# A change to a kernel

A Trainium2 kernel in raw Bass. Each change is traced through the code before it is run; then its result is given, and at the end why.

## The inputs

From the reference program:

~~~python
kernel_name = 'mk_adj_resnorm_d1_adj_256_c81e37'
~~~

The reference program's inputs, by name, type and shape:

~~~text
x: float32 [8192, 256]
adj: int32 [8192, 8192]
L0_gnn_W: float32 [256, 256]
L0_gnn_a_src: float32 [256, 1]
L0_gnn_a_dst: float32 [256, 1]
L0_gnn_W_bcdt: float32 [256, 384]
L0_gnn_b_bcdt: float32 [384]
L0_gnn_abp_w: float32 [128, 256]
L0_gnn_abp_b: float32 [256]
L0_gnn_cp_w: float32 [128, 1]
L0_gnn_cp_b: float32 [1]
L0_gnn_W_hz: float32 [256, 1024]
L0_gnn_b_hz: float32 [1024]
L0_gnn_out_w: float32 [512, 256]
L0_gnn_out_b: float32 [256]
L0_gnn_fe1_w: float32 [256, 512]
L0_gnn_fe1_b: float32 [512]
L0_gnn_fe_ln_g: float32 [512]
L0_gnn_fe_ln_b: float32 [512]
L0_gnn_fe2_w: float32 [512, 256]
L0_gnn_fe2_b: float32 [256]
L0_gnn_A: float32 [128]
L0_gnn_D: float32 [1]
L0_gnn_g1_w: float32 [512, 512]
L0_gnn_g1_b: float32 [512]
L0_gnn_g_ln_g: float32 [512]
L0_gnn_g_ln_b: float32 [512]
L0_gnn_g2_w: float32 [512, 256]
L0_gnn_g2_b: float32 [256]
L0_gnn_ln_g: float32 [256]
L0_gnn_ln_b: float32 [256]
~~~

## The kernel

This version passes the check below. Parts that the changes do not touch are left out, as marked.

~~~python
from contextlib import ExitStack
import concourse.bass as bass
from concourse import mybir
F32 = mybir.dt.float32
F32R = mybir.dt.float32r
BF16 = mybir.dt.bfloat16
I32 = mybir.dt.int32
ALU = mybir.AluOpType
ACT = mybir.ActivationFunctionType
AX = mybir.AxisListType
RED = bass.bass_isa.ReduceOp
P = 128
# ... lines 13 to 15 left out
STRIPS = 4
# ... lines 17 to 19 left out
    N, F = x.shape
    TILES = N // P
    GROUPS = N // ROWS
    FK = F // P
# ... lines 24 to 34 left out
            ident=sb("ident", [P, P]), identb=sb("identb", [P, P], BF16),
# ... lines 36 to 48 left out
def project(nc, dims, x, w, keep, wh_rows, r_row, dsh_row):
    F, TILES, FK, FE = dims["F"], dims["TILES"], dims["FK"], dims["FE"]
    SLOTS = 2
    ident, identb, s_all, d_all = keep["ident"], keep["identb"], keep["s"], keep["d"]
    q_all, f_all, ext, flag, whsum = keep["q"], keep["f"], keep["ext"], keep["flag"], keep["whsum"]
    with ExitStack() as ctx:
# ... lines 55 to 64 left out
        wh = sb("wh", [P, SLOTS, FE])
# ... lines 66 to 69 left out
        bias = sb("bias", [P, 2])
# ... lines 71 to 75 left out
        ps_w = ctx.enter_context(nc.psum_tensor("ps_w", [P, SLOTS, 512], F32))
# ... lines 77 to 106 left out
                def store(i, k):
                    sp.wait_ge(wh_ready, i * SLOTS + k + 1 + SLOTS)
                    sp.dma_start(wh_rows[bass.ds((i * SLOTS + k) * P, P), :], wh[:, k, :]).then_inc(wh_stored[k], 16)
# ... lines 110 to 219 left out
def attend(nc, dims, adj, keep, wh_rows, att_rows, r_row, dsh_row):
    F, TILES, GROUPS, FE, NCH = (dims[k] for k in ("F", "TILES", "GROUPS", "FE", "NCH"))
# ... lines 222 to 226 left out
    identb, ident = keep["identb"], keep["ident"]
    q_all, f_all, flag = keep["q"], keep["f"], keep["flag"]
    with ExitStack() as ctx:
        def sb(name, shape, dt=F32):
            return ctx.enter_context(nc.sbuf_tensor(name, shape, dt))
# ... lines 232 to 244 left out
        acc = ctx.enter_context(nc.psum_tensor("acc", [P, STRIPS, 512], F32))
        turned = ctx.enter_context(nc.psum_tensor("turned", [P, CHUNK, 1024], BF16))
# ... lines 247 to 265 left out
        with nc.Block() as block:
# ... lines 267 to 309 left out
            def _(pe):
                def turn(n, m, k):
                    if k == 0:
                        pe.wait_ge(mask_ready, n + 1)
                    pe.wait_ge(q_made, n * CHUNK + k + 1)
                    for s in range(STRIPS):
                        last = nc.tensor.transpose(turned[:, k, s * P:(s + 1) * P], mask[:, m, s, k * P:(k + 1) * P], identb[:, :])
                    last.then_inc(turn_done, 1)
                def products(n, c, g, k, first=False, final=False):
# ... lines 319 to 330 left out
                    for s in range(STRIPS):
                        cols = slice(s * P, (s + 1) * P)
                        last = nc.tensor.matmul(acc[:, s, 0:FE], q_lo[:, k, cols], g_hi[:, bass.ds(j, 1), :].rearrange("p a f -> p (a f)"),
# ... lines 334 to 385 left out
            def _(act):
# ... lines 387 to 400 left out
                def body(base, g_out=None):
                    for k in range(BODY):
                        high_part(base + k, k)
                        if g_out is not None and k == 3:
                            evacuate(g_out)
# ... lines 406 to 422 left out
def split_parts(nc, dims, keep, wh_rows, g_hi, g_lo, adj_sb):
    TILES, FE = dims["TILES"], dims["FE"]
    f_all = keep["f"]
    SLOTS, PER = 2, 4
    with ExitStack() as ctx:
# ... lines 428 to 438 left out
        with nc.Block() as block:
# ... lines 440 to 448 left out
            def _(act):
                with act.Fori(0, STEPS) as i:
                    for k in range(SLOTS):
                        act.wait_ge(rows_in[k], i * 16 + 16)
                        for t in range(PER):
                            tile = i * (SLOTS * PER) + (k * PER + t)
                            nc.scalar.activation(g_hi[:, bass.ds(tile, 1), :].rearrange("p a f -> p (a f)"), slot(k)[:, t, :], ACT.Copy,
                                                 scale=f_all[:, bass.ds(tile, 1)]).then_inc(hi_made, 1)
# ... lines 457 to 468 left out
def slow_path(nc, dims, adj, keep, wh_rows, att_rows, dsh_row, sem, sb, buf, acc, turned):
    F, TILES, FE = dims["F"], dims["TILES"], dims["FE"]
    W = CHUNK * P
    C = dims["N"] // W
    ident, s_all, ext = keep["ident"], keep["s"], keep["ext"]
# ... lines 474 to 479 left out
    mx = sb("sl_mx", [P, C])
    row = sb("sl_row", [P, 6])
    in1, in2, stored = sem("sl_in1"), sem("sl_in2"), sem("sl_stored")
# ... lines 483 to 486 left out
    turn, wt_done, prod = sem("sl_turn"), sem("sl_wt_done"), sem("sl_prod")
# ... lines 488 to 517 left out
    def tensor(pe):
        with pe.Fori(0, TILES) as t:
            with pe.Fori(0, C) as c:
                n = t * C + c
                pe.wait_ge(pick2, n + 1)
                for k in range(CHUNK):
                    last = nc.tensor.transpose(ps_t[:, k * P:(k + 1) * P], picked[:, k * P:(k + 1) * P], ident[:, :])
                last.then_inc(turn, 1)
                pe.wait_ge(wt_done, n + 1)
                for k in range(CHUNK):
                    last = nc.tensor.matmul(acc[:, 0, 0:FE], wt[:, k * P:(k + 1) * P], whc[:, k, :],
# ... lines 529 to 535 left out
    def vector(dve):
# ... lines 537 to 539 left out
        with dve.Fori(0, TILES) as t:
            with dve.Fori(0, C) as c:
                dve.wait_ge(in1, (t * C + c) * 32 + 32)
                neighbours(dsh, pick1, t * C + c + 1)
                nc.vector.tensor_reduce(mx[:, bass.ds(c, 1)], picked, AX.X, ALU.max).then_inc(max_done, 1)
            def step(i, ins):
                ins.then_inc(row_step, 1)
                dve.wait_ge(row_step, t * 6 + (i + 7))
# ... lines 548 to 555 left out
            dve.wait_ge(stored, t * 16 + 16)
            nc.vector.memset(total, 0.0).then_inc(zeroed, 1)
            with dve.Fori(0, C) as c:
                n = t * C + c
                dve.wait_ge(in2, n * 48 + 48)
                nc.vector.tensor_scalar(z, dsh, row[:, 0:1], row[:, 3:4], ALU.add, ALU.min).then_inc(z_done, 1)
                dve.wait_ge(z_done, n + 1)
                nc.vector.scalar_tensor_tensor(out=lz, in0=z, scalar=SLOPE, in1=z, op0=ALU.mult, op1=ALU.max).then_inc(lz_done, 1)
                dve.wait_ge(ex_done, n + 1)
                neighbours(ex, pick2, n + 1)
                dve.wait_ge(turn, n + 1)
# ... lines 567 to 570 left out
                nc.vector.tensor_tensor(total, total, acc[:, 0, 0:FE], ALU.add).then_inc(add_done, 1)
    return dict(sync=sync, pool=pool, tensor=tensor, scalar=scalar, vector=vector)
def fuse(nc, dims, x, w, keep, wh_rows, att_rows, out):
    F, TILES, GROUPS, FE, FK, N = (dims[k] for k in ("F", "TILES", "GROUPS", "FE", "FK", "N"))
    S = w["abp_w"].shape[0]
    DI = w["fe1_w"].shape[1]
    G1 = w["g1_w"].shape[1]
    ident, whsum = keep["ident"], keep["whsum"]
# ... lines 579 to 588 left out
    with ExitStack() as ctx:
        def sb(name, shape, dt=F32):
            return ctx.enter_context(nc.sbuf_tensor(name, shape, dt))
# ... lines 592 to 595 left out
        vec = {n: sb(n + "_bc", [P, w[n].shape[0]]) for n in spread}
        cpw = sb("cpw_bc", [P, S])
        cpb1 = sb("cpb1", [P, 1])
        d2 = sb("d2", [P, 1])
        half = sb("minus_half", [P, 1])
        prepare(nc, w, mats, bias_of, bias_at, NB, LO_ROW, hi, lo, brow, ones, vec, cpw, cpb1, d2, half)
        def rows(name, width, dt=F32):
            return sb(name, [P, STRIPS, width], dt)
        wh, xr, num = rows("wh_in", FE), rows("x_in", F), rows("att_in", FE)
        wht_hi, wht_lo = rows("wht_hi", F, F32R), rows("wht_lo", F, F32R)
        vt_hi, vt_lo = rows("vt_hi", DI, F32R), rows("vt_lo", DI, F32R)
        abt_hi, abt_lo = rows("abt_hi", S, F32R), rows("abt_lo", S, F32R)
        v, th = rows("v", DI), rows("th", DI)
        ab, e = rows("ab", S), rows("e", S)
        hs0 = rows("hs0", F)
        ha, hs, he, fused = rows("ha", F), rows("hs", F), rows("he", F), rows("fused", F)
        tg = rows("tg", F)
        cj = rows("cj", S)
        st = {n: rows("st_" + n, 6) for n in ("fe", "g", "f", "o")}
        mv = {n: rows("mv_" + n, 2) for n in ("fe", "g", "f", "o")}
        ve = {n: rows("ve_" + n, 3) for n in ("fe", "g", "f", "o")}
        sc = rows("sc", 8)
        ps = ctx.enter_context(nc.psum_tensor("ps", [P, 8, 512], F32))
        steps = ["in_wh", "in_x", "in_att",
# ... lines 620 to 623 left out
                 "t_g", "hi_g", "lo_g", "g2", "tg", "dl", "hh", "m", "f", "f_st", "f_mv", "f_ve", "f_rs", "f_nm", "f_xh", "f_g", "f_n", "y",
                 "o_st", "o_mv", "o_ve", "o_rs", "o_nm", "o_out", "settled", "stored"]
        dma_steps = ("in_wh", "in_x", "in_att", "stored")
        sems = {n: ctx.enter_context(nc.semaphore("fu_" + n)) for n in steps if n not in dma_steps}
        for n in dma_steps:
            for s in range(STRIPS):
                sems[n, s] = ctx.enter_context(nc.semaphore(f"fu_{n}{s}"))
        class Strip:
            def __init__(self, eng, g, s):
                self.eng, self.g, self.s = eng, g, s
            def need(self, *names):
                for n in names:
                    if n in dma_steps:
                        self.eng.wait_ge(sems[n, self.s], self.g * 16 + 32)
                    else:
                        self.eng.wait_ge(sems[n], self.g * STRIPS + (self.s + 1 + STRIPS))
            def free(self, *names):
                for n in names:
                    if n in dma_steps:
                        self.eng.wait_ge(sems[n, self.s], self.g * 16 + 16)
                    else:
                        self.eng.wait_ge(sems[n], self.g * STRIPS + (self.s + 1))
            def settle(self):
                self.eng.sem_inc(sems["settled"], 1)
            def done(self, name, ins):
                if name in dma_steps:
                    ins.then_inc(sems[name, self.s], 16)
                else:
                    ins.then_inc(sems[name], 1)
        with nc.Block() as block:
            @block.sync
            def _(sp):
                for n in steps:
                    if n in dma_steps:
                        for s in range(STRIPS):
                            sp.sem_inc(sems[n, s], 16)
                    else:
                        sp.sem_inc(sems[n], STRIPS)
        xg = x.rearrange("(g s p) f -> g s p f", s=STRIPS, p=P)
        whg = wh_rows.rearrange("(g s p) f -> g s p f", s=STRIPS, p=P)
        attg = att_rows.rearrange("(g s p) f -> g s p f", s=STRIPS, p=P)
        outg = out.rearrange("(g s p) f -> g s p f", s=STRIPS, p=P)
        with nc.Block() as block:
            @block.sync
            def _(sp):
                with sp.Fori(0, GROUPS) as g:
                    for s in range(STRIPS):
                        k = Strip(sp, g, s)
                        k.free("hs0", "t_wh")
                        k.done("in_wh", sp.dma_start(wh[:, s, :], whg[bass.ds(g, 1), s].rearrange("g p f -> (g p) f")))
                    for s in range(STRIPS):
                        k = Strip(sp, g, s)
                        k.free("hn", "wr")
                        k.done("in_att", sp.dma_start(num[:, s, :], attg[bass.ds(g, 1), s].rearrange("g p f -> (g p) f")))
                    for s in range(STRIPS):
# ... lines 679 to 698 stand in the diff
                        nc.tensor.matmul(o, a_hi, hi[mat][:, i, c0:c1], start=False, stop=False)
# ... lines 700 to 819 stand in the diff
            def _(pool):
                def inverse_std(k, n):
                    k.need(n + "_mv")
                    k.settle()
                    k.done(n + "_ve", nc.gpsimd.tensor_scalar(ve[n][:, k.s, 0:1], mv[n][:, k.s, 1:2], EPS, None, ALU.add))
                    k.need(n + "_ve")
                    k.done(n + "_rs", nc.gpsimd.tensor_tensor(ve[n][:, k.s, 1:2], ve[n][:, k.s, 0:1], half[:, :], ALU.pow))
                    k.need(n + "_rs")
# ... lines 828 to 954 stand in the diff
    with ExitStack() as ctx:
        def sb(name, shape, dt=F32):
            return ctx.enter_context(nc.sbuf_tensor(name, shape, dt))
        def sem(name):
            return ctx.enter_context(nc.semaphore(name))
        raw = sb("raw", [P, SLOTS, WIDE])
        braw = sb("braw", [LO_ROW + 1, NB])
        bhi = sb("bhi", [LO_ROW + 1, NB], F32R)
        small = sb("small", [P, 2])
        araw = sb("araw", [LO_ROW + 1, cpw.shape[1]])
        raw_in = [sem(f"wp_raw_in{k}") for k in range(SLOTS)]
        vec_in = sem("wp_vec_in")
        bias_in = sem("wp_bias_in")
        cleared = sem("wp_cleared")
        hi_made = sem("wp_hi_made")
        lo_made = sem("wp_lo_made")
        bias_hi = sem("wp_bias_hi")
        summed = sem("wp_summed")
        done = sem("wp_done")
        S = cpw.shape[1]
        DT = bias_at["W_bcdt"] + 2 * S
        n_vec = len(vec) + 3
        n_bias = 2 * len(mats) + 2
        with nc.Block() as block:
            @block.sync
            def _(sp):
                for i, (n, (m, k, c)) in enumerate(mats.items()):
                    if i >= SLOTS:
                        sp.wait_ge(lo_made, i - SLOTS + 1)
                    sp.dma_start(raw[:, i % SLOTS, 0:k * c].rearrange("p (k c) -> p k c", k=k),
                                 m.rearrange("(k p) c -> p k c", p=P)).then_inc(raw_in[i % SLOTS], 16)
            @block.scalar
            def _(act):
# ... lines 988 to 994 left out
                for n, t in vec.items():
                    act.dma_start(t[:, :], w[n].partition_broadcast(P)).then_inc(vec_in, 16)
                act.dma_start(cpw[:, :], w["cp_w"].rearrange("s o -> (s o)").partition_broadcast(P)).then_inc(vec_in, 16)
                act.dma_start(small[:, 0:1], w["cp_b"].partition_broadcast(P)).then_inc(vec_in, 16)
                act.dma_start(small[:, 1:2], w["D"].partition_broadcast(P)).then_inc(vec_in, 16)
                for i, (n, (m, k, c)) in enumerate(mats.items()):
                    act.wait_ge(raw_in[i % SLOTS], 16 * (i // SLOTS + 1))
                    nc.scalar.copy(hi[n][:, :, :].rearrange("p k c -> p (k c)"), raw[:, i % SLOTS, 0:k * c]).then_inc(hi_made, 1)
                act.wait_ge(summed, 2)
                act.wait_ge(cleared, 1)
                nc.scalar.copy(brow[0:1, :], braw[0:1, :]).then_inc(bias_hi, 1)
                nc.scalar.copy(bhi[LO_ROW:LO_ROW + 1, :], braw[LO_ROW:LO_ROW + 1, :]).then_inc(bias_hi, 1)
# ... lines 1007 to 1011 left out
            def _(dve):
                nc.vector.memset(ones[:, :].bitcast(F32), 1.0).then_inc(done, 1)
                for i, (n, (m, k, c)) in enumerate(mats.items()):
                    dve.wait_ge(hi_made, i + 1)
                    nc.vector.tensor_tensor(lo[n][:, :, :].rearrange("p k c -> p (k c)"), raw[:, i % SLOTS, 0:k * c],
                                            hi[n][:, :, :].rearrange("p k c -> p (k c)").bitcast(F32), ALU.subtract).then_inc(lo_made, 1)
                dve.wait_ge(bias_in, 16 * n_bias)
                for r in (0, LO_ROW):
                    nc.vector.tensor_tensor(braw[r:r + 1, DT:DT + S], braw[r:r + 1, DT:DT + S], araw[r:r + 1, :], ALU.add).then_inc(summed, 1)
                dve.wait_ge(vec_in, 16 * n_vec)
                nc.vector.tensor_scalar(cpb1[:, :], small[:, 0:1], 1.0, None, ALU.add).then_inc(done, 1)
                nc.vector.tensor_scalar(d2[:, :], small[:, 1:2], 2.0, None, ALU.mult).then_inc(done, 1)
                dve.wait_ge(bias_hi, 2)
                nc.vector.tensor_tensor(brow[LO_ROW:LO_ROW + 1, :], braw[LO_ROW:LO_ROW + 1, :], bhi[LO_ROW:LO_ROW + 1, :].bitcast(F32),
                                        ALU.subtract).then_inc(done, 1)
# ... lines 1027 to 1044 left out
~~~

## The check

Each version is built for the chip and then run in the instruction-level simulator with its race detector on. The run must end, and the outputs must be finite and agree with the reference within bounds. A version can fail by a data race, a semaphore race, a deadlock, NaN or inf, wrong values, a read of memory that it has not written, or a refusal by the build. The simulator fills memory that was never written with NaN and refuses most reads of bytes that still belong to an earlier tile. The race detector takes semaphore waits and drains, with what follows from them, as order. Queue order serves between TensorE's matmuls and transposes, except in the row-tile case below; on another engine it does not order a compute instruction's write after an earlier compute instruction's read, whatever the distance. It also counts as data races, when nothing orders them, two engines on one PSUM bank and 32-partition quadrant, reads included; two matmuls from different row tiles of one tiling mode into one bank and quadrant; and two Pool instructions in which different Q7 cores both read or both write the same 16 partitions, the cores being counted from each operand's start partition. A wait on an engine's compute instruction covers its earlier compute instructions. Most reads of SBUF or PSUM bytes last written under another tensor's name are refused, padding included.

## Change 1, to the kernel above

~~~diff
--- before.py
+++ after.py
@@ -679,20 +679,22 @@
                         k = Strip(sp, g, s)
                         k.free("y")
                         k.done("in_x", sp.dma_start(xr[:, s, :], xg[bass.ds(g, 1), s].rearrange("g p f -> (g p) f")))
+            half_of = dict(t_wh=0, fe1=1, bc=0, t_fe=1, fe2=0, t_ab=1, abp=0, t_hs0=1, hz_h=0, hz_z=1, t_u=0, out=1,
+                           t_co=0, g1=1, t_g=0, g2=1)
+            def bank(name, k):
+                return ps[:, half_of[name] * STRIPS + k.s, :]
+            def blocks(t, k, n):
+                return [t[:, k.s, i * P:(i + 1) * P] for i in range(n)]
             @block.tensor
             def _(pe):
-                place = {n: i for i, n in enumerate(
-                    ("t_wh", "fe1", "bc", "t_ab", "abp", "t_fe", "fe2", "t_hs0", "hz_h", "hz_z", "t_u", "out", "t_co", "g1", "t_g", "g2"))}
-                def bank(name, s):
-                    return ps[:, place[name] % 2 * STRIPS + s, :]
-                def turn(k, name, blocks):
-                    for i, b in enumerate(blocks):
-                        last = nc.tensor.transpose(bank(name, k.s)[:, i * P:(i + 1) * P], b, ident[:, :])
+                def turn(k, name, parts):
+                    for i, b in enumerate(parts):
+                        last = nc.tensor.transpose(bank(name, k)[:, i * P:(i + 1) * P], b, ident[:, :])
                     k.done(name, last)
                 def product(k, name, mat, left_hi, left_lo, c0=0, c1=None):
                     _, nk, nc_ = mats[mat]
                     c1 = nc_ if c1 is None else c1
-                    o = bank(name, k.s)[:, 0:c1 - c0]
+                    o = bank(name, k)[:, 0:c1 - c0]
                     nc.tensor.matmul(o, ones[:, :], brow[:, bias_at[mat] + c0:bias_at[mat] + c1], start=True, stop=False)
                     for i in range(nk):
                         a_hi, a_lo = left_hi[:, k.s, i * P:(i + 1) * P], left_lo[:, k.s, i * P:(i + 1) * P]
@@ -700,120 +702,143 @@
                         nc.tensor.matmul(o, a_hi, lo[mat][:, i, c0:c1], start=False, stop=False)
                         last = nc.tensor.matmul(o, a_lo, hi[mat][:, i, c0:c1], start=False, stop=i == nk - 1)
                     k.done(name, last)
+                def t_wh(k):
+                    k.need("in_wh")
+                    k.free("lo_g")
+                    turn(k, "t_wh", blocks(wh, k, FK))
+                def fe1(k):
+                    k.need("lo_wh")
+                    k.free("tg")
+                    product(k, "fe1", "fe1_w", wht_hi, wht_lo)
+                def bc(k):
+                    product(k, "bc", "W_bcdt", wht_hi, wht_lo)
+                def t_fe(k):
+                    k.need("fe_v")
+                    turn(k, "t_fe", blocks(v, k, DI // P))
+                def fe2(k):
+                    k.need("lo_fe", "ab")
+                    product(k, "fe2", "fe2_w", vt_hi, vt_lo)
+                def t_ab(k):
+                    turn(k, "t_ab", [ab[:, k.s, :]])
+                def abp(k):
+                    k.need("lo_ab", "he")
+                    product(k, "abp", "abp_w", abt_hi, abt_lo)
+                def t_hs0(k):
+                    k.need("hs0")
+                    turn(k, "t_hs0", blocks(hs0, k, FK))
+                def hz(k):
+                    k.need("lo_hs0")
+                    product(k, "hz_h", "W_hz", wht_hi, wht_lo, 0, DI)
+                    product(k, "hz_z", "W_hz", wht_hi, wht_lo, DI, 2 * DI)
+                def t_u(k):
+                    k.need("u")
+                    turn(k, "t_u", blocks(v, k, DI // P))
+                def out_(k):
+                    k.need("lo_u")
+                    product(k, "out", "out_w", vt_hi, vt_lo)
+                def t_co(k):
+                    k.need("hs", "ha")
+                    turn(k, "t_co", blocks(ha, k, FK) + blocks(hs, k, FK))
+                def g1(k):
+                    k.need("lo_co")
+                    product(k, "g1", "g1_w", vt_hi, vt_lo)
+                def t_g(k):
+                    k.need("g_v")
+                    turn(k, "t_g", blocks(v, k, G1 // P))
+                def g2(k):
+                    k.need("lo_g")
+                    product(k, "g2", "g2_w", vt_hi, vt_lo)
                 with pe.Fori(0, GROUPS) as g:
-                    strips = [Strip(pe, g, s) for s in range(STRIPS)]
-                    for k in strips:
-                        k.need("in_wh")
-                        k.free("lo_g")
-                        turn(k, "t_wh", [wh[:, k.s, i * P:(i + 1) * P] for i in range(FK)])
-                    for k in strips:
-                        k.need("lo_wh")
-                        k.free("tg")
-                        product(k, "fe1", "fe1_w", wht_hi, wht_lo)
-                    for k in strips:
-                        product(k, "bc", "W_bcdt", wht_hi, wht_lo)
-                    for k in strips:
-                        k.need("ab", "fe_xh")
-                        turn(k, "t_ab", [ab[:, k.s, :]])
-                    for k in strips:
-                        k.need("lo_ab")
-                        product(k, "abp", "abp_w", abt_hi, abt_lo)
-                    for k in strips:
-                        k.need("fe_v")
-                        turn(k, "t_fe", [v[:, k.s, i * P:(i + 1) * P] for i in range(DI // P)])
-                    for k in strips:
-                        k.need("lo_fe", "hs0")
-                        product(k, "fe2", "fe2_w", vt_hi, vt_lo)
-                    for k in strips:
-                        turn(k, "t_hs0", [hs0[:, k.s, i * P:(i + 1) * P] for i in range(FK)])
-                    for k in strips:
-                        k.need("lo_hs0", "he")
-                        product(k, "hz_h", "W_hz", wht_hi, wht_lo, 0, DI)
-                    for k in strips:
-                        product(k, "hz_z", "W_hz", wht_hi, wht_lo, DI, 2 * DI)
-                    for k in strips:
-                        k.need("u")
-                        turn(k, "t_u", [v[:, k.s, i * P:(i + 1) * P] for i in range(DI // P)])
-                    for k in strips:
-                        k.need("lo_u")
-                        product(k, "out", "out_w", vt_hi, vt_lo)
-                    for k in strips:
-                        k.need("hs", "ha")
-                        turn(k, "t_co", [t[:, k.s, i * P:(i + 1) * P] for t in (ha, hs) for i in range(FK)])
-                    for k in strips:
-                        k.need("lo_co")
-                        product(k, "g1", "g1_w", vt_hi, vt_lo)
-                    for k in strips:
-                        k.need("g_v")
-                        turn(k, "t_g", [v[:, k.s, i * P:(i + 1) * P] for i in range(G1 // P)])
-                    for k in strips:
-                        k.need("lo_g")
-                        product(k, "g2", "g2_w", vt_hi, vt_lo)
-            def bank_of(i, s):
-                return ps[:, i % 2 * STRIPS + s, :]
+                    a, b, c, d = (Strip(pe, g, s) for s in range(STRIPS))
+                    t_wh(a), t_wh(b), fe1(a), t_wh(c), fe1(b), t_wh(d), fe1(c), fe1(d)
+                    bc(a), bc(b), bc(c), t_fe(a), bc(d), t_fe(b)
+                    fe2(a), t_ab(a), t_fe(c), fe2(b), t_ab(b), t_fe(d), abp(a), fe2(c), t_ab(c), abp(b)
+                    t_hs0(a), fe2(d), t_ab(d), abp(c), t_hs0(b)
+                    hz(a), abp(d), t_hs0(c), hz(b), t_hs0(d), hz(c), t_u(a), hz(d), t_u(b)
+                    out_(a), t_u(c), out_(b), t_u(d), out_(c), t_co(a), out_(d), t_co(b)
+                    g1(a), t_co(c), g1(b), t_co(d), g1(c), t_g(a), g1(d)
+                    g2(a), t_g(b), g2(b), t_g(c), g2(c), t_g(d), g2(d)
             @block.scalar
             def _(act):
-                def high(k, name, src_step, dst, src, width, scale=1.0):
-                    k.need(src_step)
-                    k.done(name, nc.scalar.activation(dst[:, k.s, 0:width], src[:, 0:width], ACT.Copy, scale=scale))
-                with act.Fori(0, GROUPS) as g:
-                    strips = [Strip(act, g, s) for s in range(STRIPS)]
-                    for k in strips:
-                        k.free("hz_z")
-                        high(k, "hi_wh", "t_wh", wht_hi, bank_of(0, k.s), F)
-                    for k in strips:
-                        k.need("fe_nm")
-                        k.done("fe_xh", nc.scalar.activation(v[:, k.s, :], bank_of(1, k.s), ACT.Identity,
-                                                             scale=ve["fe"][:, k.s, 1:2], bias=ve["fe"][:, k.s, 2:3]))
-                    for k in strips:
-                        k.need("mx")
-                        k.done("e", nc.scalar.activation(e[:, k.s, :], bank_of(2, k.s)[:, 2 * S:3 * S], ACT.Exp,
-                                                         bias=sc[:, k.s, 0:1], accum_out=sc[:, k.s, 1:2]))
-                    for k in strips:
-                        high(k, "hi_ab", "t_ab", abt_hi, bank_of(3, k.s), S)
-                    for k in strips:
-                        k.need("fe_n")
-                        k.done("fe_th", nc.scalar.activation(th[:, k.s, :], v[:, k.s, :], ACT.Tanh, scale=0.5))
-                    for k in strips:
-                        high(k, "hi_fe", "t_fe", vt_hi, bank_of(5, k.s), DI, 0.5)
-                    for k in strips:
-                        high(k, "hi_hs0", "t_hs0", wht_hi, bank_of(7, k.s), F)
-                    for k in strips:
-                        k.need("fe2")
-                        k.done("he", nc.scalar.copy(he[:, k.s, :], bank_of(6, k.s)[:, 0:F]))
-                    for k in strips:
-                        k.need("hz_z", "fe_v")
-                        k.done("z_th", nc.scalar.activation(th[:, k.s, :], bank_of(9, k.s), ACT.Tanh, scale=0.5))
-                    for k in strips:
-                        k.need("fe2")
-                        high(k, "hi_u", "t_u", vt_hi, bank_of(10, k.s), DI, 0.5)
-                    for k in strips:
-                        k.need("out", "c1")
-                        k.done("hs", nc.scalar.activation(hs[:, k.s, :], bank_of(11, k.s)[:, 0:F], ACT.Copy, scale=sc[:, k.s, 4:5]))
-                    for k in strips:
-                        high(k, "hi_co", "t_co", vt_hi, bank_of(12, k.s), G1)
-                    for k in strips:
-                        k.need("g_nm")
-                        k.done("g_xh", nc.scalar.activation(v[:, k.s, :], bank_of(13, k.s), ACT.Identity,
-                                                            scale=ve["g"][:, k.s, 1:2], bias=ve["g"][:, k.s, 2:3]))
-                    for k in strips:
-                        k.need("g_n")
-                        k.done("g_th", nc.scalar.activation(th[:, k.s, :], v[:, k.s, :], ACT.Tanh, scale=0.5))
-                    for k in strips:
-                        high(k, "hi_g", "t_g", vt_hi, bank_of(14, k.s), G1, 0.5)
-                    for k in strips:
-                        k.need("g2")
-                        k.done("tg", nc.scalar.activation(tg[:, k.s, :], bank_of(15, k.s)[:, 0:F], ACT.Tanh, scale=0.5))
-                    for k in strips:
-                        k.need("f_nm")
-                        k.done("f_xh", nc.scalar.activation(fused[:, k.s, :], fused[:, k.s, :], ACT.Identity,
-                                                            scale=ve["f"][:, k.s, 1:2], bias=ve["f"][:, k.s, 2:3]))
-                    for k in strips:
-                        k.need("o_nm")
-                        k.done("o_out", nc.scalar.activation(fused[:, k.s, :], fused[:, k.s, :], ACT.Identity,
-                                                             scale=ve["o"][:, k.s, 1:2], bias=ve["o"][:, k.s, 2:3]))
-                        k.need("o_out")
-                        k.done("stored", act.dma_start(outg[bass.ds(g, 1), k.s].rearrange("g p f -> (g p) f"), fused[:, k.s, :]))
+                def high(k, name, dst, width, scale=1.0):
+                    k.need("t_" + name)
+                    k.done("hi_" + name, nc.scalar.activation(dst[:, k.s, 0:width], bank("t_" + name, k)[:, 0:width], ACT.Copy, scale=scale))
+                def normal(k, n, dst, src):
+                    k.need(n + "_nm")
+                    k.done({"fe": "fe_xh", "g": "g_xh", "f": "f_xh", "o": "o_out"}[n],
+                           nc.scalar.activation(dst, src, ACT.Identity, scale=ve[n][:, k.s, 1:2], bias=ve[n][:, k.s, 2:3]))
+                def hi_wh(k):
+                    k.free("hz_z")
+                    high(k, "wh", wht_hi, F)
+                def fe_xh(k):
+                    k.free("t_g")
+                    normal(k, "fe", v[:, k.s, :], bank("fe1", k))
+                def e_(k):
+                    k.need("mx")
+                    k.done("e", nc.scalar.activation(e[:, k.s, :], bank("bc", k)[:, 2 * S:3 * S], ACT.Exp,
+                                                     bias=sc[:, k.s, 0:1], accum_out=sc[:, k.s, 1:2]))
+                def fe_th(k):
+                    k.need("fe_n")
+                    k.done("fe_th", nc.scalar.activation(th[:, k.s, :], v[:, k.s, :], ACT.Tanh, scale=0.5))
+                def hi_fe(k):
+                    k.free("g2")
+                    high(k, "fe", vt_hi, DI, 0.5)
+                def hi_ab(k):
+                    high(k, "ab", abt_hi, S)
+                def he_(k):
+                    k.need("fe2")
+                    k.free("f")
+                    k.done("he", nc.scalar.copy(he[:, k.s, :], bank("fe2", k)[:, 0:F]))
+                def hi_hs0(k):
+                    high(k, "hs0", wht_hi, F)
+                def z_th(k):
+                    k.need("hz_z", "fe_v")
+                    k.done("z_th", nc.scalar.activation(th[:, k.s, :], bank("hz_z", k), ACT.Tanh, scale=0.5))
+                def hi_u(k):
+                    high(k, "u", vt_hi, DI, 0.5)
+                def hs_(k):
+                    k.need("out", "c1")
+                    k.done("hs", nc.scalar.activation(hs[:, k.s, :], bank("out", k)[:, 0:F], ACT.Copy, scale=sc[:, k.s, 4:5]))
+                def hi_co(k):
+                    high(k, "co", vt_hi, G1)
+                def g_xh(k):
+                    normal(k, "g", v[:, k.s, :], bank("g1", k))
+                def g_th(k):
+                    k.need("g_n")
+                    k.done("g_th", nc.scalar.activation(th[:, k.s, :], v[:, k.s, :], ACT.Tanh, scale=0.5))
+                def hi_g(k):
+                    high(k, "g", vt_hi, G1, 0.5)
+                def tg_(k):
+                    k.need("g2")
+                    k.free("m")
+                    k.done("tg", nc.scalar.activation(tg[:, k.s, :], bank("g2", k)[:, 0:F], ACT.Tanh, scale=0.5))
+                def f_xh(k):
+                    normal(k, "f", fused[:, k.s, :], fused[:, k.s, :])
+                def store(k):
+                    normal(k, "o", fused[:, k.s, :], fused[:, k.s, :])
+                    k.need("o_out")
+                    k.done("stored", act.dma_start(outg[bass.ds(k.g, 1), k.s].rearrange("g p f -> (g p) f"), fused[:, k.s, :]))
+                def body(g, tail):
+                    a, b, c, d = (Strip(act, g, s) for s in range(STRIPS))
+                    prev = [Strip(act, g - 1, s) for s in range(STRIPS)]
+                    def last(step, i):
+                        if tail:
+                            step(prev[i])
+                    hi_wh(a), hi_wh(b), hi_wh(c), hi_wh(d)
+                    fe_xh(a), fe_xh(b), fe_xh(c), fe_th(a), fe_xh(d)
+                    e_(a), fe_th(b), e_(b), last(f_xh, 0), fe_th(c), e_(c), hi_fe(a), fe_th(d), e_(d), last(f_xh, 1)
+                    hi_fe(b), he_(a), hi_ab(a), hi_fe(c), he_(b), hi_ab(b), hi_fe(d), he_(c), hi_ab(c), hi_hs0(a)
+                    he_(d), hi_ab(d), hi_hs0(b), z_th(a), hi_hs0(c), last(f_xh, 2), z_th(b), hi_hs0(d), last(f_xh, 3), z_th(c), hi_u(a), z_th(d), hi_u(b)
+                    hs_(a), hi_u(c), hs_(b), hi_u(d), hs_(c), hi_co(a), hs_(d), hi_co(b)
+                    hi_co(c), last(store, 0), g_xh(a), hi_co(d), last(store, 1), g_th(a), g_xh(b), last(store, 2), g_th(b), g_xh(c), hi_g(a), last(store, 3), g_th(c), g_xh(d)
+                    hi_g(b), tg_(a), g_th(d), hi_g(c), tg_(b), hi_g(d), tg_(c), tg_(d)
+                body(0, False)
+                with act.Fori(1, GROUPS) as g:
+                    body(g, True)
+                for s in range(STRIPS):
+                    f_xh(Strip(act, GROUPS - 1, s))
+                for s in range(STRIPS):
+                    store(Strip(act, GROUPS - 1, s))
                 for s in range(STRIPS):
                     act.wait_ge(sems["stored", s], 16 * (GROUPS + 1))
             @block.gpsimd
@@ -828,127 +853,181 @@
                     k.settle()
                     k.done(n + "_nm", nc.gpsimd.tensor_scalar(ve[n][:, k.s, 2:3], mv[n][:, k.s, 0:1], ve[n][:, k.s, 1:2], -1.0,
                                                               ALU.mult, ALU.mult))
-                with pool.Fori(0, GROUPS) as g:
-                    strips = [Strip(pool, g, s) for s in range(STRIPS)]
-                    for k in strips:
-                        inverse_std(k, "fe")
-                    for k in strips:
-                        inverse_std(k, "g")
-                    for k in strips:
-                        k.need("hs", "ha", "he")
-                        k.done("dl", nc.gpsimd.tensor_tensor(ha[:, k.s, :], ha[:, k.s, :], hs[:, k.s, :], ALU.subtract))
-                        k.done("hh", nc.gpsimd.tensor_tensor(he[:, k.s, :], he[:, k.s, :], hs[:, k.s, :], ALU.add))
-                    for k in strips:
+                def fe_n(k):
+                    k.need("fe_g")
+                    k.done("fe_n", nc.gpsimd.tensor_tensor(v[:, k.s, :], v[:, k.s, :], vec["fe_ln_b"][:, :], ALU.add))
+                def f_n(k):
+                    k.need("f_g")
+                    k.done("f_n", nc.gpsimd.tensor_tensor(fused[:, k.s, :], fused[:, k.s, :], vec["ln_b"][:, :], ALU.add))
+                def y(k):
+                    k.need("f_n", "in_x")
+                    k.done("y", nc.gpsimd.tensor_tensor(fused[:, k.s, :], fused[:, k.s, :], xr[:, k.s, :], ALU.add))
+                def differences(k):
+                    k.need("hs", "ha", "he", "t_co")
+                    k.done("dl", nc.gpsimd.tensor_tensor(ha[:, k.s, :], ha[:, k.s, :], hs[:, k.s, :], ALU.subtract))
+                    k.done("hh", nc.gpsimd.tensor_tensor(he[:, k.s, :], he[:, k.s, :], hs[:, k.s, :], ALU.add))
+                def body(g, tail):
+                    a, b, c, d = (Strip(pool, g, s) for s in range(STRIPS))
+                    prev = [Strip(pool, g - 1, s) for s in range(STRIPS)] if tail else []
+                    inverse_std(a, "fe"), inverse_std(b, "fe"), fe_n(a), inverse_std(c, "fe"), fe_n(b), inverse_std(d, "fe"), fe_n(c), fe_n(d)
+                    for k in prev:
                         inverse_std(k, "f")
-                    for k in strips:
+                    for k in prev:
+                        f_n(k), y(k)
+                    for k in prev:
                         inverse_std(k, "o")
+                    differences(a), differences(b)
+                    inverse_std(a, "g"), differences(c), inverse_std(b, "g"), differences(d), inverse_std(c, "g"), inverse_std(d, "g")
+                body(0, False)
+                with pool.Fori(1, GROUPS) as g:
+                    body(g, True)
+                prev = [Strip(pool, GROUPS - 1, s) for s in range(STRIPS)]
+                for k in prev:
+                    inverse_std(k, "f")
+                for k in prev:
+                    f_n(k), y(k)
+                for k in prev:
+                    inverse_std(k, "o")
             @block.vector
             def _(dve):
-                def low(k, name, hi_step, dst, src, hi_t, width, scale=1.0):
-                    k.need(hi_step)
-                    k.done(name, nc.vector.scalar_tensor_tensor(out=dst[:, k.s, 0:width], in0=src[:, 0:width], scalar=scale,
-                                                                in1=hi_t[:, k.s, 0:width].bitcast(F32), op0=ALU.mult, op1=ALU.subtract))
-                def moments(strips, n, src):
-                    for k in strips:
-                        k.need({"fe": "fe1", "g": "g1", "f": "f", "o": "y"}[n])
-                        k.done(n + "_st", nc.vector.bn_stats(st[n][:, k.s, :], src(k)))
-                    for k in strips:
-                        k.need(n + "_st")
-                        k.settle()
-                        k.done(n + "_mv", nc.vector.bn_aggr(mv[n][:, k.s, :], st[n][:, k.s, :]))
-                def scale_shift(strips, n, t, gain, shift):
-                    for k in strips:
-                        k.need(n + "_xh")
-                        k.done(n + "_g", nc.vector.tensor_tensor(t[:, k.s, :], t[:, k.s, :], vec[gain][:, :], ALU.mult))
-                    for k in strips:
-                        k.need(n + "_g")
-                        k.done(n + "_n", nc.vector.tensor_tensor(t[:, k.s, :], t[:, k.s, :], vec[shift][:, :], ALU.add))
-                def twice_silu(strips, n):
-                    for k in strips:
-                        k.need(n + "_th")
-                        k.done(n + "_v", nc.vector.scalar_tensor_tensor(out=v[:, k.s, :], in0=th[:, k.s, :], scalar=1.0, in1=v[:, k.s, :],
-                                                                        op0=ALU.add, op1=ALU.mult))
-                with dve.Fori(0, GROUPS) as g:
-                    strips = [Strip(dve, g, s) for s in range(STRIPS)]
-                    for k in strips:
-                        low(k, "lo_wh", "hi_wh", wht_lo, bank_of(0, k.s), wht_hi, F)
-                    moments(strips, "fe", lambda k: bank_of(1, k.s))
-                    for k in strips:
-                        k.need("bc")
-                        k.done("mx", nc.vector.tensor_reduce(sc[:, k.s, 0:1], bank_of(2, k.s)[:, 2 * S:3 * S], AX.X, ALU.max, negate=True))
-                    scale_shift(strips, "fe", v, "fe_ln_g", "fe_ln_b")
-                    for k in strips:
-                        k.need("e")
-                        k.done("es", nc.vector.reciprocal(sc[:, k.s, 2:3], sc[:, k.s, 1:2]))
-                    for k in strips:
-                        k.free("cd")
-                        k.done("cd", nc.vector.scalar_tensor_tensor(out=cj[:, k.s, :], in0=bank_of(2, k.s)[:, S:2 * S], scalar=1.0, in1=cpw[:, :],
-                                                                    op0=ALU.mult, op1=ALU.mult, accum_out=sc[:, k.s, 3:4]))
-                    for k in strips:
-                        k.need("es")
-                        k.done("ab", nc.vector.scalar_tensor_tensor(out=ab[:, k.s, :], in0=e[:, k.s, :], scalar=sc[:, k.s, 2:3],
-                                                                    in1=bank_of(2, k.s)[:, 0:S], op0=ALU.mult, op1=ALU.mult))
-                    for k in strips:
-                        k.need("cd")
-                        k.done("c1", nc.vector.tensor_tensor(sc[:, k.s, 4:5], sc[:, k.s, 3:4], cpb1[:, :], ALU.add))
-                    for k in strips:
-                        low(k, "lo_ab", "hi_ab", abt_lo, bank_of(3, k.s), abt_hi, S)
-                    twice_silu(strips, "fe")
-                    for k in strips:
-                        k.need("abp")
-                        k.done("hs0", nc.vector.tensor_tensor(hs0[:, k.s, :], bank_of(4, k.s)[:, 0:F], wh[:, k.s, 0:F], ALU.mult))
-                    for k in strips:
-                        low(k, "lo_fe", "hi_fe", vt_lo, bank_of(5, k.s), vt_hi, DI, 0.5)
-                    for k in strips:
-                        low(k, "lo_hs0", "hi_hs0", wht_lo, bank_of(7, k.s), wht_hi, F)
-                    for k in strips:
+                def low(k, name, dst, hi_t, width, scale=1.0):
+                    k.need("hi_" + name)
+                    k.done("lo_" + name, nc.vector.scalar_tensor_tensor(
+                        out=dst[:, k.s, 0:width], in0=bank("t_" + name, k)[:, 0:width], scalar=scale,
+                        in1=hi_t[:, k.s, 0:width].bitcast(F32), op0=ALU.mult, op1=ALU.subtract))
+                def moments(k, n, made, src):
+                    k.need(made)
+                    k.done(n + "_st", nc.vector.bn_stats(st[n][:, k.s, :], src))
+                def mean_var(k, n):
+                    k.need(n + "_st")
+                    k.settle()
+                    k.done(n + "_mv", nc.vector.bn_aggr(mv[n][:, k.s, :], st[n][:, k.s, :]))
+                def gain(k, n, t, by):
+                    k.need(n + "_xh")
+                    k.done(n + "_g", nc.vector.tensor_tensor(t[:, k.s, :], t[:, k.s, :], vec[by][:, :], ALU.mult))
+                def twice_silu(k, n):
+                    k.need(n + "_th")
+                    k.done(n + "_v", nc.vector.scalar_tensor_tensor(out=v[:, k.s, :], in0=th[:, k.s, :], scalar=1.0, in1=v[:, k.s, :],
+                                                                    op0=ALU.add, op1=ALU.mult))
+                def lo_wh(k):
+                    low(k, "wh", wht_lo, wht_hi, F)
+                def fe_st(k):
+                    moments(k, "fe", "fe1", bank("fe1", k))
+                def fe_mv(k):
+                    mean_var(k, "fe")
+                def fe_g(k):
+                    gain(k, "fe", v, "fe_ln_g")
+                def mx(k):
+                    k.need("bc")
+                    k.done("mx", nc.vector.tensor_reduce(sc[:, k.s, 0:1], bank("bc", k)[:, 2 * S:3 * S], AX.X, ALU.max, negate=True))
+                def c_dot(k):
+                    k.need("e")
+                    k.free("cd")
+                    k.done("cd", nc.vector.scalar_tensor_tensor(out=cj[:, k.s, :], in0=bank("bc", k)[:, S:2 * S], scalar=1.0, in1=cpw[:, :],
+                                                                op0=ALU.mult, op1=ALU.mult, accum_out=sc[:, k.s, 3:4]))
+                def ab_(k):
+                    k.done("es", nc.vector.reciprocal(sc[:, k.s, 2:3], sc[:, k.s, 1:2]))
+                    k.need("es")
+                    k.done("ab", nc.vector.scalar_tensor_tensor(out=ab[:, k.s, :], in0=e[:, k.s, :], scalar=sc[:, k.s, 2:3],
+                                                                in1=bank("bc", k)[:, 0:S], op0=ALU.mult, op1=ALU.mult))
+                def c1(k):
+                    k.need("cd")
+                    k.done("c1", nc.vector.tensor_tensor(sc[:, k.s, 4:5], sc[:, k.s, 3:4], cpb1[:, :], ALU.add))
+                def fe_v(k):
+                    twice_silu(k, "fe")
+                def lo_fe(k):
+                    low(k, "fe", vt_lo, vt_hi, DI, 0.5)
+                def lo_ab(k):
+                    low(k, "ab", abt_lo, abt_hi, S)
+                def hs0_(k):
+                    k.need("abp")
+                    k.done("hs0", nc.vector.tensor_tensor(hs0[:, k.s, :], bank("abp", k)[:, 0:F], wh[:, k.s, 0:F], ALU.mult))
+                def lo_hs0(k):
+                    low(k, "hs0", wht_lo, wht_hi, F)
+                def attention(ks):
+                    for k in ks:
                         k.need("in_att")
                         k.done("nn", nc.vector.tensor_scalar(sc[:, k.s, 5:6], num[:, k.s, F:F + 1], 0.0, None, ALU.is_equal))
-                    for k in strips:
+                    for k in ks:
                         k.need("nn")
                         k.done("ws", nc.vector.scalar_tensor_tensor(out=sc[:, k.s, 6:7], in0=sc[:, k.s, 5:6], scalar=float(N),
                                                                     in1=num[:, k.s, F:F + 1], op0=ALU.mult, op1=ALU.add))
-                    for k in strips:
+                    for k in ks:
                         k.need("ws")
                         k.done("wr", nc.vector.reciprocal(sc[:, k.s, 7:8], sc[:, k.s, 6:7]))
-                    for k in strips:
+                    for k in ks:
                         k.done("hn", nc.vector.scalar_tensor_tensor(out=ha[:, k.s, :], in0=whsum[:, :], scalar=sc[:, k.s, 5:6],
                                                                     in1=num[:, k.s, 0:F], op0=ALU.mult, op1=ALU.add))
-                    for k in strips:
+                    for k in ks:
                         k.need("wr", "hn")
                         k.done("ha", nc.vector.tensor_scalar(ha[:, k.s, :], ha[:, k.s, :], sc[:, k.s, 7:8], None, ALU.mult))
-                    for k in strips:
-                        k.need("z_th")
-                        k.done("w", nc.vector.scalar_tensor_tensor(out=v[:, k.s, :], in0=th[:, k.s, :], scalar=1.0, in1=bank_of(9, k.s),
-                                                                   op0=ALU.add, op1=ALU.mult))
-                    for k in strips:
-                        k.need("w")
-                        k.done("u", nc.vector.scalar_tensor_tensor(out=v[:, k.s, :], in0=v[:, k.s, :], scalar=d2[:, :], in1=bank_of(8, k.s),
-                                                                   op0=ALU.add, op1=ALU.mult))
-                    for k in strips:
-                        low(k, "lo_u", "hi_u", vt_lo, bank_of(10, k.s), vt_hi, DI, 0.5)
-                    for k in strips:
-                        low(k, "lo_co", "hi_co", vt_lo, bank_of(12, k.s), vt_hi, G1)
-                    moments(strips, "g", lambda k: bank_of(13, k.s))
-                    scale_shift(strips, "g", v, "g_ln_g", "g_ln_b")
-                    twice_silu(strips, "g")
-                    for k in strips:
-                        low(k, "lo_g", "hi_g", vt_lo, bank_of(14, k.s), vt_hi, G1, 0.5)
-                    for k in strips:
-                        k.need("tg", "dl")
-                        k.done("m", nc.vector.scalar_tensor_tensor(out=tg[:, k.s, :], in0=tg[:, k.s, :], scalar=1.0, in1=ha[:, k.s, :],
-                                                                   op0=ALU.add, op1=ALU.mult))
-                    for k in strips:
-                        k.need("m", "hh")
-                        k.free("stored")
-                        k.done("f", nc.vector.scalar_tensor_tensor(out=fused[:, k.s, :], in0=tg[:, k.s, :], scalar=0.5, in1=he[:, k.s, :],
-                                                                   op0=ALU.mult, op1=ALU.add))
-                    moments(strips, "f", lambda k: fused[:, k.s, :])
-                    scale_shift(strips, "f", fused, "ln_g", "ln_b")
-                    for k in strips:
-                        k.need("f_n", "in_x")
-                        k.done("y", nc.vector.tensor_tensor(fused[:, k.s, :], fused[:, k.s, :], xr[:, k.s, :], ALU.add))
-                    moments(strips, "o", lambda k: fused[:, k.s, :])
+                def u_(k):
+                    k.need("z_th")
+                    k.done("w", nc.vector.scalar_tensor_tensor(out=v[:, k.s, :], in0=th[:, k.s, :], scalar=1.0, in1=bank("hz_z", k),
+                                                               op0=ALU.add, op1=ALU.mult))
+                    k.need("w")
+                    k.done("u", nc.vector.scalar_tensor_tensor(out=v[:, k.s, :], in0=v[:, k.s, :], scalar=d2[:, :], in1=bank("hz_h", k),
+                                                               op0=ALU.add, op1=ALU.mult))
+                def lo_u(k):
+                    low(k, "u", vt_lo, vt_hi, DI, 0.5)
+                def lo_co(k):
+                    low(k, "co", vt_lo, vt_hi, G1)
+                def g_st(k):
+                    moments(k, "g", "g1", bank("g1", k))
+                def g_mv(k):
+                    mean_var(k, "g")
+                def g_gn(k):
+                    gain(k, "g", v, "g_ln_g")
+                    k.need("g_g")
+                    k.done("g_n", nc.vector.tensor_tensor(v[:, k.s, :], v[:, k.s, :], vec["g_ln_b"][:, :], ALU.add))
+                def g_v(k):
+                    twice_silu(k, "g")
+                def lo_g(k):
+                    low(k, "g", vt_lo, vt_hi, G1, 0.5)
+                def m(k):
+                    k.need("tg", "dl")
+                    k.done("m", nc.vector.scalar_tensor_tensor(out=tg[:, k.s, :], in0=tg[:, k.s, :], scalar=1.0, in1=ha[:, k.s, :],
+                                                               op0=ALU.add, op1=ALU.mult))
+                def f(k):
+                    k.need("m", "hh")
+                    k.free("stored")
+                    k.done("f", nc.vector.scalar_tensor_tensor(out=fused[:, k.s, :], in0=tg[:, k.s, :], scalar=0.5, in1=he[:, k.s, :],
+                                                               op0=ALU.mult, op1=ALU.add))
+                def f_st(k):
+                    moments(k, "f", "f", fused[:, k.s, :])
+                def f_mv(k):
+                    mean_var(k, "f")
+                def f_g(k):
+                    gain(k, "f", fused, "ln_g")
+                def o_st(k):
+                    moments(k, "o", "y", fused[:, k.s, :])
+                def o_mv(k):
+                    mean_var(k, "o")
+                def body(g, tail):
+                    a, b, c, d = (Strip(dve, g, s) for s in range(STRIPS))
+                    prev = [Strip(dve, g - 1, s) for s in range(STRIPS)]
+                    def last(step, *of):
+                        for i in of if tail else ():
+                            step(prev[i])
+                    lo_wh(a), lo_wh(b), last(m, 0), lo_wh(c), last(m, 1), lo_wh(d)
+                    fe_st(a), fe_mv(a), last(m, 2), fe_st(b), fe_mv(b), fe_g(a), fe_st(c), fe_mv(c), fe_g(b), last(m, 3)
+                    fe_st(d), fe_mv(d), fe_g(c), mx(a), last(f, 0), fe_g(d), mx(b), last(f, 1), last(f_st, 0), c_dot(a), ab_(a)
+                    mx(c), fe_v(a), last(f, 2), last(f_st, 1), last(f_mv, 0, 1), c_dot(b), ab_(b), fe_v(b), last(f, 3), mx(d), lo_fe(a)
+                    c_dot(c), ab_(c), fe_v(c), lo_fe(b), lo_ab(a), c_dot(d), ab_(d), fe_v(d), lo_fe(c), lo_ab(b), hs0_(a), last(f_st, 2, 3), last(f_mv, 2, 3), lo_fe(d)
+                    lo_ab(c), hs0_(b), lo_hs0(a), lo_ab(d), hs0_(c), lo_hs0(b), hs0_(d), lo_hs0(c), lo_hs0(d)
+                    c1(a), c1(b), c1(c), c1(d)
+                    last(f_g, 0, 1), u_(a), last(f_g, 2, 3), u_(b), lo_u(a), attention([a, b]), u_(c), lo_u(b), u_(d)
+                    lo_u(c), attention([c, d]), lo_u(d), last(o_st, 0), last(o_mv, 0), lo_co(a), last(o_st, 1), last(o_mv, 1), lo_co(b), lo_co(c)
+                    last(o_st, 2, 3), last(o_mv, 2, 3), g_st(a), g_mv(a), lo_co(d)
+                    g_gn(a), g_st(b), g_mv(b), g_v(a), g_gn(b), g_st(c), g_mv(c), g_v(b), lo_g(a), g_gn(c), g_st(d), g_mv(d), g_v(c), lo_g(b), g_gn(d)
+                    g_v(d), lo_g(c), lo_g(d)
+                body(0, False)
+                with dve.Fori(1, GROUPS) as g:
+                    body(g, True)
+                prev = [Strip(dve, GROUPS - 1, s) for s in range(STRIPS)]
+                for step in (m, f, f_st, f_mv, f_g, o_st, o_mv):
+                    for k in prev:
+                        step(k)
 def prepare(nc, w, mats, bias_of, bias_at, NB, LO_ROW, hi, lo, brow, ones, vec, cpw, cpb1, d2, half):
     WIDE = max(k * c for _, k, c in mats.values())
     SLOTS = 2
~~~

### Trace

1. Hunks in order.
 - Shared helpers: `half_of` gives each product one of two halves, and `bank` gives `ps[:, half*4+s, :]`, eight banks, two per strip.
 - PE: the same products as functions in a staggered order. The order of t_ab, abp, t_fe and fe2 changes; several `need`s move.
 - ACT: the same, with new `free("t_g")`, `free("g2")`, `free("f")`, `free("m")`. The f and o tails run one group late (`prev`, Strip with `g - 1`).
 - Pool: `fe_n`, `f_n` and `y` move here, and `differences` also needs `t_co`.
 - DVE: staggered, with the tail late. `c_dot` now needs `e`. Body 0 and an epilogue stand outside `Fori(1, GROUPS)`.

2. Do the semaphore counts still name the right strip? `need` waits for g*4+s+5, `free` for g*4+s+1, after an initial 4. At g=0, s=0 these are 5 and 1; at g=3, s=2 they are 19 and 15; the last strip needs GROUPS*4+4. This holds if each name increments a, b, c, d. Walking PE: `t_fe(a), bc(d), t_fe(b) ... t_fe(c) ... t_fe(d)`, and likewise t_ab, abp, t_hs0, t_co and t_g, all in order. DVE `attention([a, b])` then `[c, d]` is in order, and tails go 0, 1, 2, 3. Every moved name has a single incrementing engine: fe_n, f_n and y only on Pool, g_n only on DVE. No semaphore race arises.

3. PSUM, half 0 of strip a: t_wh, bc, fe2, abp, hz_h, t_u, t_co, t_g. bc follows fe1, which needs lo_wh, and lo_wh needs hi_wh. fe2 needs `"lo_fe", "ab"`. bc's readers are mx, e, c_dot and ab; c_dot stands before ab on DVE, and a wait on ab covers it. abp needs he, the only reader of fe2. hz_h follows t_hs0, which needs hs0, abp's reader. t_u needs u. t_co follows out, which needs lo_u. t_g follows g1, which needs lo_co. The next t_wh frees lo_g. Each overwrite is held.

4. Half 1: fe1, t_fe, t_ab, t_hs0, hz_z, out, g1, g2. fe1 frees tg. t_fe needs fe_v, behind fe_th, fe_n, fe_g and fe_xh. t_ab follows fe2(k), so lo_fe is done, and `need("ab")` there covers its input. t_hs0 follows abp (lo_ab). hz_z follows `need("lo_hs0")`. out comes after u and z_th; g1 comes after hs, through t_co; g2 comes after lo_g, past g_st and g_xh. Closed.

5. Could ACT and DVE touch one bank together? For bc, e needs mx, and c_dot begins `k.need("e")`, so e's read ends before c_dot and ab read. But does another strip's mx matter? It reads another bank. For fe1, fe_xh needs fe_nm, from fe_mv, after fe_st. Each low needs its high. w needs z_th. The g1 pair is shaped like fe1. No collision.

6. v and th. fe_xh(g) overwrites v: `free("t_g")` holds it behind PE's last read, which itself needed g_v. Pool's fe_n needs fe_g; fe_th needs fe_n; fe_v needs fe_th. w rewrites v while t_fe may read? z_th needs hz_z, later on PE than t_fe. z_th overwrites th after fe_v. g_xh follows g1, later on PE than t_u. g_th needs g_n, later on DVE than w.

7. Split operands. hi_wh frees hz_z. hi_hs0 waits t_hs0, after bc on PE. hi_fe frees g2; hi_u, hi_co and hi_g wait for transposes that follow fe2, out and g1. The low halves follow their highs. abt is rewritten after t_ab(g), later than abp(g-1).

8. Late tail: ha, he, hs, tg. hn(g) writes ha; its earlier reader m(g-1) is on DVE itself, where queue order does not serve. f opens with `k.need("m", "hh")` and stands before attention, so the wait closes it. dl writes ha in place only after t_co, and m needs dl. he_(g) has `free("f")`, which is f(g-1). hs_(g) needs c1(g), behind f(g-1) on DVE, itself behind hh and dl. tg_(g) has `free("m")`; f's read of tg is also finished, because hs_ waited c1, later on DVE than f. These all hold.

9. fused: f(g-1) frees `stored` at (g-1)*16+16, thus store(g-2), issued in body g-1. For body 1 this is 16, the initial value. f_xh needs f_nm, past f_st; f_g, f_n, y and o_st each wait on the one before; store waits o_out before its DMA. xr: in_x(g) frees y(g-1), which needed in_x(g-1). Two DMAs never share a semaphore in flight here.

10. Small columns. sc[1], sc[2] and sc[3] are rewritten only behind e(g), which needs mx(g), later on DVE than their readers in g-1. sc[4] follows cd(g), past ACT's hs(g-1). sc[5:8]: in_att frees hn and wr; ha's read of sc[7] was waited by t_co(g-1), whose chain reaches DVE before attention(g). mv and ve of the f and o sets are released through f_xh, f_g and stored. The Pool operations use all 128 partitions from the same start, so no core crosses; the Trainium skill's warning on Pool concerns partitions another core wrote.

11. Deadlock? Body g: m(0) needs tg and dl of g-1, issued already. fe_g(b) needs inverse_std(b), which Pool issues before fe_n(a). mx(d) needs bc(d), behind t_fe(a), behind fe_v(a), already issued by DVE. lo_fe(a) needs hi_fe(a), behind f_xh(0); Pool reaches it after fe_n(d), and DVE has passed fe_g(d) and f_mv(0, 1). lo_ab(a) needs he_(a): f(0) is passed.

12. Further: hs0_(a) needs abp(a), behind t_fe(d); fe_v(d) stands earlier. lo_ab(d) needs fe2(d), behind t_hs0(a), and hs0_(a) is passed. lo_hs0(c) needs abp(d), behind hz(a): lo_hs0(a) and lo_ab(d) are earlier. lo_hs0(d) stands behind f_xh(2), whose f_mv(2) is earlier.

13. End of body: o_st(0) needs y(0); all four f_g precede. lo_co(d) stands on ACT behind store(0) and g_xh(a); Pool needs o_mv 0..3, t_co(a), t_co(b) and g_mv(a), all already issued. g_gn(b) needs differences(c), behind t_co(c), behind g1(a). lo_g(a) is behind g_xh(c), behind differences(d) and t_co(d), after g1(b). g_v(d) is behind tg_(a), g2(a) and lo_g(a), passed. in_x(g) blocks sync until y(g-1) in body g, while in_wh and in_att of g are already out. No cycle.

14. Body 0 skips `last`, so the Strip with g = -1 is never used. The epilogues on ACT, Pool and DVE process group GROUPS-1 in chain order, and the final wait is 16*(GROUPS+1). Pool operands are all SBUF. Arithmetic is unchanged, and no tensor is added.

15. The riskiest access is hn(g) overwriting ha after m(g-1) on the same engine, closed by `k.need("m", "hh")` in f. Nothing found fails; the forecast is a pass, with residual risk in the long interleaving.

Verdict before the run: it passes the check (chance of passing: 87 in 100).

### Result

The version passed the check.

## Why change 1 passed

A near version deadlocked:

~~~text
DeadlockException: Deadlock detected!
simulate(): machine quiescent with 34 timeline(s) still parked — deadlock:
  core 0 I-3227: parked on SemWait { wait: SyncWait { sync_type: semaphore, id: 207, ant_name: Some("fu_lo_u"), wait_mode: sem_ge_reg, wait_value: None, wait_reg: Some("PE_tmp_2939") }, receive_overhead_ns: 29 }
  core 0 I-3695: parked on SemWait { wait: SyncWait { sync_type: semaphore, id: 253, ant_name: Some("fu_o_nm"), wait_mode: sem_ge_reg, wait_value: None, wait_reg: Some("Activation_tmp_3609") }, receive_overhead_ns: 8 }
[cut]
~~~

From that version to this one:

~~~diff
--- before.py
+++ after.py
@@ -830,6 +830,6 @@
                     hi_fe(b), he_(a), hi_ab(a), hi_fe(c), he_(b), hi_ab(b), hi_fe(d), he_(c), hi_ab(c), hi_hs0(a)
                     he_(d), hi_ab(d), hi_hs0(b), z_th(a), hi_hs0(c), last(f_xh, 2), z_th(b), hi_hs0(d), last(f_xh, 3), z_th(c), hi_u(a), z_th(d), hi_u(b)
-                    hs_(a), hi_u(c), last(store, 0), hs_(b), hi_u(d), last(store, 1), hs_(c), hi_co(a), last(store, 2), hs_(d), hi_co(b), last(store, 3)
-                    hi_co(c), g_xh(a), hi_co(d), g_th(a), g_xh(b), g_th(b), g_xh(c), hi_g(a), g_th(c), g_xh(d)
+                    hs_(a), hi_u(c), hs_(b), hi_u(d), hs_(c), hi_co(a), hs_(d), hi_co(b)
+                    hi_co(c), last(store, 0), g_xh(a), hi_co(d), last(store, 1), g_th(a), g_xh(b), last(store, 2), g_th(b), g_xh(c), hi_g(a), last(store, 3), g_th(c), g_xh(d)
                     hi_g(b), tg_(a), g_th(d), hi_g(c), tg_(b), hi_g(d), tg_(c), tg_(d)
                 body(0, False)
@@ -1019,5 +1019,5 @@
                     last(f_g, 0, 1), u_(a), last(f_g, 2, 3), u_(b), lo_u(a), attention([a, b]), u_(c), lo_u(b), u_(d)
                     lo_u(c), attention([c, d]), lo_u(d), last(o_st, 0), last(o_mv, 0), lo_co(a), last(o_st, 1), last(o_mv, 1), lo_co(b), lo_co(c)
-                    last(o_st, 2), last(o_mv, 2), g_st(a), g_mv(a), lo_co(d), last(o_st, 3), last(o_mv, 3)
+                    last(o_st, 2, 3), last(o_mv, 2, 3), g_st(a), g_mv(a), lo_co(d)
                     g_gn(a), g_st(b), g_mv(b), g_v(a), g_gn(b), g_st(c), g_mv(c), g_v(b), lo_g(a), g_gn(c), g_st(d), g_mv(d), g_v(c), lo_g(b), g_gn(d)
                     g_v(d), lo_g(c), lo_g(d)
~~~

The easiest break is a cycle between the late tail and the current group. On ACT, `last(store, 0)` waits for `fu_o_nm`, which Pool makes only after `last(o_mv, 0)` on DVE. That stands after `lo_u(d)`, which needs `hi_u(d)`. In the passing version the line `hi_co(c), last(store, 0), g_xh(a), hi_co(d), last(store, 1)` comes after the line that issues `hi_u(d)`.

The near version had `hi_u(c), last(store, 0), hs_(b), hi_u(d)`. There `hi_u(d)` waited behind the store that depended on it. The message fits: ACT parked on `fu_o_nm`, and PE on `fu_lo_u`, likely in `out_(d)`. Its other early stores closed similar loops, for example `last(store, 1)` before `hi_co(a)`, with `last(o_mv, 1)` after `lo_co(a)`.

The DVE line matters too. Pool runs all four `inverse_std(k, "o")` before any "g" one. With `last(o_mv, 3)` after `lo_co(d)`, `g_xh(a)` would wait for it, while `hi_co(d)` stood behind `g_xh(a)`. `last(o_mv, 2, 3), g_st(a), g_mv(a), lo_co(d)` breaks that loop. It was not run alone.

The deciding rule is queue order: each engine issues in order and stops at its wait, so no wait may depend on a later instruction of its own queue.

The trace in hindsight. The forecast was right. Step 13 decided it: it follows `lo_co(d)` behind `store(0)` and `g_xh(a)` and finds "o_mv 0..3" already issued, the order the near version lacked. Step 15 names the overwrite of `ha` by `hn` as riskiest; its guard is real, but the near run shows that the tight margin lay in the queue order. Step 13 does not follow stores 1 to 3 singly. Recounted, each has its `o_mv` behind nothing that ACT issues later: `o_mv` 1 follows `lo_co(a)`, and 2 and 3 follow `lo_co(c)`, whose high parts ACT issues before `last(store, 0)`. The pass settles the doubt about the long interleaving in the simulator; the chip was not run.

To carry over. When a late tail of the previous group is woven into the in-order queues of several engines, follow each tail wait through its producers and check that none stands behind an instruction that the waiting engine issues later, including producers held by a batch such as Pool's four "o" steps.
